# A change to a kernel

A Trainium2 kernel in Tile. Each change is traced through the code before it is run; then its result is given, and at the end why.

## The inputs

The reference program's inputs, by name, type and shape:

~~~text
L0_attn_x: float32 [4, 1024, 128]
L0_attn_qkv_w: float32 [128, 384]
L0_attn_qkv_b: float32 [384]
L0_attn_out_w: float32 [128, 128]
L0_attn_out_b: float32 [128]
L0_ffn_router_w: float32 [8, 128]
L0_ffn_rg: float32 [8, 128, 512]
L0_ffn_ru: float32 [8, 128, 512]
L0_ffn_rd: float32 [8, 512, 128]
L0_ffn_sg: float32 [128, 1024]
L0_ffn_su: float32 [128, 1024]
L0_ffn_sd: float32 [1024, 128]
L1_attn_ln_gamma: float32 [128]
L1_attn_ln_beta: float32 [128]
L1_attn_Wq: float32 [128, 128]
L1_attn_bq: float32 [128]
L1_attn_Wk: float32 [128, 128]
L1_attn_bk: float32 [128]
L1_attn_Wv: float32 [128, 128]
L1_attn_bv: float32 [128]
L1_attn_Wo: float32 [128, 128]
L1_attn_bo: float32 [128]
L1_attn_mu: float32 [1, 1, 1, 1]
L1_ffn_wqkv: float32 [2, 128, 1536]
L1_ffn_q_scale: float32 [2, 64]
L1_ffn_k_scale: float32 [2, 64]
L1_ffn_wo: float32 [2, 512, 128]
L1_ffn_ln_g: float32 [2, 128]
L1_ffn_ln_b: float32 [2, 128]
L1_ffn_w1: float32 [2, 128, 682]
L1_ffn_b1: float32 [2, 682]
L1_ffn_w2: float32 [2, 341, 128]
L1_ffn_b2: float32 [2, 128]
L2_attn_g: float32 [1]
L2_attn_uv_w: float32 [640, 128]
L2_attn_gamma: float32 [2, 128]
L2_attn_beta: float32 [2, 128]
L2_attn_w_rel: float32 [255]
L2_attn_o_w: float32 [128, 256]
L2_attn_res_scale: float32 [128]
L2_ffn_router_w: float32 [8, 128]
L2_ffn_wg: float32 [8, 128, 512]
L2_ffn_wu: float32 [8, 128, 512]
L2_ffn_wd: float32 [8, 512, 128]
L3_attn_Wq: float32 [128, 128]
L3_attn_Wk: float32 [128, 128]
L3_attn_Wv: float32 [128, 128]
L3_attn_Wb: float32 [16, 128]
L3_attn_Wo: float32 [128, 128]
L3_attn_conv_q: float32 [128, 4]
L3_attn_conv_k: float32 [128, 4]
L3_attn_conv_v: float32 [128, 4]
L3_attn_o_norm_w: float32 [8]
L3_ffn_W1: float32 [128, 512]
L3_ffn_b1: float32 [512]
L3_ffn_quantum_phases: float32 [512]
L3_ffn_quantum_weights_real: float32 [512]
L3_ffn_quantum_weights_imag: float32 [512]
L3_ffn_W2: float32 [512, 128]
L3_ffn_b2: float32 [128]
~~~

## The kernel

This version passes the check below. Parts that the changes do not touch are left out, as marked.

~~~python
from contextlib import ExitStack
from types import SimpleNamespace
import numpy as np
import concourse.bass as bass
import concourse.tile as tile
from concourse import mybir
from concourse._compat import with_exitstack
F32 = mybir.dt.float32
R = mybir.dt.float32r
I32 = mybir.dt.int32
U32 = mybir.dt.uint32
AF = mybir.ActivationFunctionType
ALU = mybir.AluOpType
AX = mybir.AxisListType
PSUM = bass.MemoryType.PSUM
DRAM = bass.MemoryType.DRAM
P = 128
B, L, D = 4, 1024, 128
T = B * L
W = 512
NT = T // W
TT = T // P
E, CAP = 8, 640
SLOTS = E * CAP
HID = 341
VW = 168
HCH = ((0, 128), (128, 128), (256, 85))
def _order_heads(w, perm):
    n = w.shape[0]
    return w.reshape(n, 16, 8)[:, :, list(perm)].reshape(n, 128)
def _pad_heads(w, one=0.0):
    n = w.shape[0]
    out = np.full((n, 16, 9), one, np.float32)
    out[:, :, :8] = w.reshape(n, 16, 8)
    return np.concatenate([out.reshape(n, 144), np.zeros((n, VW - 144), np.float32)], 1)
def _chunks(w):
    n = w.shape[0] // 128
    return w.reshape(n, 128, -1).transpose(1, 0, 2).reshape(128, -1)
def _constants():
    i = np.arange(128)
    f32 = np.float32
    cols = {
# ... lines 43 to 49 stand in the diff
        "down8": np.broadcast_to(8 - np.arange(8), (128, 8)),
        "base8": np.broadcast_to(CAP * np.arange(8), (128, 8)),
# ... lines 52 to 59 stand in the diff
        c = np.asarray(c, f32)
        const.append(c)
        at[name] = (n, c.shape[1])
        n += c.shape[1]
    pos = np.arange(L, dtype=f32)
    def angles(freq):
        return (pos[None, :] * freq[:, None].astype(f32)).astype(np.float64)
    a = angles((10000.0 ** (np.arange(0, 8, 2) / 8)).astype(f32))
    rot0 = np.stack(
        [np.tile(np.cos(a), (32, 1)), np.tile(np.concatenate([-np.sin(a), np.sin(a)]), (16, 1))], 1
    )
    half = np.arange(0, 64, 2, dtype=f32)
    inv = (f32(1.0) / (10000.0 ** (half / f32(64)).astype(np.float64)).astype(f32)).astype(f32)
    a = angles(inv)
# ... lines 74 to 82 stand in the diff
    )
    return np.concatenate(const, 1), at, rot0.astype(f32), rot1.astype(f32), rot2.astype(f32)
_EVEN, _ODD = [0, 2, 4, 6], [1, 3, 5, 7]
def _layout(i):
    f = {k: np.asarray(v) for k, v in i.items()}
    const, at, rot0, rot1, rot2 = _constants()
    out = {"const": const, "rot0": rot0, "rot1": rot1, "rot2": rot2}
    out["xT"] = f["L0_attn_x"].reshape(T, D).T
    vecs, where = [], {}
    def vec(name, v):
        v = np.asarray(v)
        where[name] = (sum(x.shape[1] for x in vecs), v.shape[1])
        vecs.append(v)
    col = lambda v: v.reshape(-1, 128).T
    w, bias = f["L0_attn_qkv_w"], f["L0_attn_qkv_b"]
    ab, ba = _EVEN + _ODD, _ODD + _EVEN
    out["l0_wqk"] = np.concatenate(
        [_order_heads(w[:, s : s + 128], p) for s in (0, 128) for p in (ab, ba)], 1
    )
    for n, x in enumerate("qk"):
        for y, p in (("a", ab), ("b", ba)):
            vec(f"l0_b{x}{y}", col(_order_heads(bias[128 * n : 128 * n + 128].reshape(1, 128), p)))
    out["l0_wv"] = _pad_heads(w[:, 256:])
    out["l0_bv"] = _pad_heads(bias[256:].reshape(1, 128), 1.0)
    out["l0_wo"] = f["L0_attn_out_w"]
    vec("l0_bo", col(f["L0_attn_out_b"]))
    out["l0_rw"] = f["L0_ffn_router_w"].T
    out["l0_sg"], out["l0_su"] = f["L0_ffn_sg"], f["L0_ffn_su"]
    out["l0_sd"] = _chunks(f["L0_ffn_sd"])
    out["l0_rg"], out["l0_ru"] = f["L0_ffn_rg"], f["L0_ffn_ru"]
    out["l0_rd"] = np.stack([_chunks(x) for x in f["L0_ffn_rd"]])
    vec("l1_g", col(f["L1_attn_ln_gamma"]))
    vec("l1_b", col(f["L1_attn_ln_beta"]))
    out["l1_wqk"] = np.concatenate([f["L1_attn_Wq"].T, f["L1_attn_Wk"].T], 1)
    vec("l1_bq", col(f["L1_attn_bq"]))
    vec("l1_bk", col(f["L1_attn_bk"]))
    out["l1_wv"] = _pad_heads(f["L1_attn_Wv"].T)
    out["l1_bv"] = _pad_heads(f["L1_attn_bv"].reshape(1, 128), 1.0)
# ... lines 121 to 135 stand in the diff
        b1[:, :HID] = f["L1_ffn_b1"][n].reshape(2, HID)
        vec(f"f1_b1{n}", col(b1))
        vec(f"f1_b2{n}", col(f["L1_ffn_b2"][n]))
    out["f1_wo"] = np.stack([_chunks(x) for x in f["L1_ffn_wo"]])
    out["f1_w1"] = f["L1_ffn_w1"]
    w2 = np.zeros((2, 384, 128), np.float32)
    w2[:, :HID] = f["L1_ffn_w2"]
    out["f1_w2"] = np.stack([_chunks(x) for x in w2])
    vec("l2_g", np.repeat(f["L2_attn_g"].reshape(1, 1), 128, 0))
    uv = f["L2_attn_uv_w"].T
    out["l2_uv"] = np.concatenate([uv, np.roll(uv[:, 512:], 64, 1)], 1)
    for name in ("gamma", "beta"):
        for n in range(2):
            v = f[f"L2_attn_{name}"][n]
            vec(f"l2_{name}{n}", col(v))
            vec(f"l2_{name}{n}t", col(np.roll(v, 64)))
    rel = f["L2_attn_w_rel"]
    out["l2_rel"] = np.concatenate([np.repeat(rel[-1:], 640), rel[::-1]]).reshape(1, -1)
    vec("l2_far", np.repeat(rel[-1:].reshape(1, 1), 128, 0))
    out["l2_ow"] = _chunks(f["L2_attn_o_w"].T)
    vec("l2_rs", col(f["L2_attn_res_scale"]))
    out["l2_rw"] = f["L2_ffn_router_w"].T
    out["l2_rg"], out["l2_ru"] = f["L2_ffn_wg"], f["L2_ffn_wu"]
    out["l2_rd"] = np.stack([_chunks(x) for x in f["L2_ffn_wd"]])
    out["l3_w"] = np.concatenate(
# ... lines 161 to 174 left out
def _bc(ap, axis, n):
    ap = ap.unsqueeze(axis)
    shape = list(ap.shape)
    shape[axis] = n
    return ap.to_broadcast(shape)
def _spread(k, rinv, n, w):
    nc = k.nc
    r = w.tile([P, 4, n, P // n], F32, name="spread_r")
    nc.gpsimd.tensor_copy(
        r.rearrange("p a n m -> p (a n) m"), _bc(rinv, 2, P // n)
    )
    ps = k.misc.tile([P, W], F32, name="misc")
    for i in range(4):
        nc.tensor.transpose(
            ps[:, i * P : (i + 1) * P], r[:, i].rearrange("p n m -> p (n m)"), k.ident
        )
    return ps
def _token_sums(k, sq, sel, n):
    nc = k.nc
    st = k.misc.tile([P, W], F32, name="misc")
    for i in range(4):
        nc.tensor.matmul(
            st[:, i * n : (i + 1) * n], sq[:, i * P : (i + 1) * P], sel, start=True, stop=True
        )
    return st[:, : 4 * n]
def _inv_std(k, sq, eps, w, sel=None, n=1):
    nc = k.nc
    st = _token_sums(k, sq, k.mean[:, 0:1] if sel is None else sel, n)
    r = w.tile([P, 4 * n], F32, name=f"inv{n}")
# ... lines 204 to 221 stand in the diff
    nc = k.nc
    s = w.tile([P, 4, P], F32, name="ln_s")
    nc.gpsimd.tensor_copy(s, _bc(r[:, 4 * t : 4 * t + 4], 2, P))
    ps = k.misc.tile([P, W], F32, name="misc")
    for i in range(4):
        nc.tensor.transpose(ps[:, i * P : (i + 1) * P], s[:, i], k.ident)
    return ps
def _layer_norm(k, second=None):
    nc, tc = k.nc, k.tc
    with tc.tile_pool(name="ln", bufs=3) as w, tc.tile_pool(
        name="ln_ps", bufs=5, space=PSUM
    ) as k.misc, tc.tile_pool(name="ln_st", bufs=1, space=PSUM) as sp:
        st = sp.tile([P, W], F32, name="ln_st")
        for t in range(NT):
            c = slice(t * W, (t + 1) * W)
            mean = k.misc.tile([P, W], F32, name="misc")
            nc.tensor.matmul(mean, k.mean, k.x[:, c], start=True, stop=True)
            nc.vector.tensor_tensor(k.xn[:, c], k.x[:, c], mean, ALU.subtract)
            sq = w.tile([P, W], F32, name="sq")
            nc.scalar.activation(sq, k.xn[:, c], AF.Square)
            for i in range(4):
                nc.tensor.matmul(
                    st[:, 4 * t + i : 4 * t + i + 1],
                    sq[:, i * P : (i + 1) * P],
# ... lines 246 to 250 left out
        nc.scalar.activation(k.inv, k.var, AF.Sqrt, bias=k.eps5)
        nc.vector.reciprocal(k.inv, k.inv)
        if second is not None:
            eps, gamma, beta, dst = second
# ... lines 255 to 274 left out
class _Steps:
    def __init__(self):
        self.queue = []
    def add(self, *gens):
        self.queue += gens
    def step(self):
        while self.queue:
            try:
                next(self.queue[0])
                return
            except StopIteration:
                self.queue.pop(0)
    def until(self, gen):
        while gen in self.queue:
# ... lines 289 to 292 left out
def _project_halves(k, wts, biases, rotary, xin, hl, ps, w, adder=None):
    nc = k.nc
    for part in range(2):
        for h in range(2):
            own = slice(h * W, (h + 1) * W)
# ... lines 298 to 311 left out
            hi, lo = w.tile([P, W], R, name="phi"), w.tile([P, W], R, name="plo")
# ... lines 313 to 321 left out
def _values(k, xin, wv, bv, v, ps):
    nc = k.nc
    for t in range(0, 8, 2):
        vp = ps()
# ... lines 326 to 331 left out
def _weigh(k, v, g, kc, pts, av, cols):
    for j in range(4):
        k.nc.tensor.matmul(
# ... lines 335 to 339 left out
            tile_position=(0, 32 * j),
# ... lines 341 to 359 left out
        o = w.tile([P, W], F32, name="oT")
# ... lines 361 to 364 left out
        nc.tensor.matmul(t, wo, o, start=True, stop=True)
# ... lines 366 to 368 left out
ENGINES = {mybir.EngineType.PE, mybir.EngineType.DVE, mybir.EngineType.Activation}
def _attention0(k, a):
# ... lines 371 to 373 left out
    with ExitStack() as s:
        pool = lambda name, bufs, **kw: s.enter_context(tc.tile_pool(name=name, bufs=bufs, **kw))
        wp = pool("w0", 1)
        wqk, wv, wo = k.load(wp, a["l0_wqk"]), k.load(wp, a["l0_wv"]), k.load(wp, a["l0_wo"])
        rot = k.load(wp, a["rot0"])
        bv = wp.tile([P, VW], F32, name="bv0")
        nc.sync.dma_start(bv, a["l0_bv"].to_broadcast([P, VW]))
        wts = [[wqk[:, (2 * m + n) * P : (2 * m + n + 1) * P] for n in range(2)] for m in range(2)]
# ... lines 382 to 389 left out
        vp, op, w, w1 = pool("v", 2), pool("o", 2), pool("aw", 2), pool("aw1", 1)
        pp = pool("p", 10)
        sp, mp = pool("s", 3, space=PSUM), pool("mx", 2, space=PSUM)
        avp = pool("av", 1, space=PSUM)
        two = lambda: mp.tile([P, 2, W], F32, name="mx")
        one = lambda: two()[:, 0, :]
# ... lines 396 to 399 left out
        def load(n):
            for part, dst in ((1, ks[n % NB]), (0, qs[n % NB])):
                src = _to_heads(k.hl[n // 4][part], n % 4)
                for i in range(2):
                    nc.sync.dma_start(
                        dst[64 * i : 64 * i + 32].bitcast(F32), src[i::2].rearrange("g r t -> r g t")
                    )
            for i in range(2):
                nc.sync.dma_start(
                    qs[n % NB][64 * i + 32 : 64 * i + 34].bitcast(F32),
                    k.zero[0:2].rearrange("p (g t) -> p g t", g=2),
                )
# ... lines 412 to 464 left out
        for _ in prepare(0):
# ... lines 466 to 469 left out
        for _ in _values(k, k.xn, wv, bv, v, two):
            pass
        s.enter_context(tc.manual_schedule(engines=ENGINES))
        most = maxima()
        for _ in range(32 + AHEAD):
            next(most)
        o = waiting = None
        for n in range(16):
# ... lines 478 to 492 left out
            for qh in range(2):
                av = None
                for kc in range(8):
                    pts = []
                    for half in range(2):
# ... lines 498 to 513 left out
                        if waiting is not None:
# ... lines 515 to 517 left out
                    def waiting(half, av=av, v=v, b=b, g=g, qh=qh, kc=kc, pts=pts, o=o):
# ... lines 519 to 537 left out
        for half in range(2):
            waiting(half)
        later.finish()
def _attention1(k, a):
    nc, tc = k.nc, k.tc
    LAG = 3
    with ExitStack() as s:
        pool = lambda name, bufs, **kw: s.enter_context(tc.tile_pool(name=name, bufs=bufs, **kw))
        wp = pool("w1", 1)
        wqk, wv, wo = k.load(wp, a["l1_wqk"]), k.load(wp, a["l1_wv"]), k.load(wp, a["l1_wo"])
# ... lines 548 to 551 left out
        wts = [[wqk[:, m * P : (m + 1) * P]] for m in range(2)]
        biases = [[k.vec("l1_b" + x)] for x in "qk"]
        xp, vp, op, w = pool("xl", 1), pool("v", 2), pool("o", 2), pool("aw", 2)
        hp, pp, ep = pool("heads", 2), pool("p", 18), pool("e", 4)
        big = pool("big", 3, space=PSUM)
        misc = pool("misc", 1, space=PSUM)
        avp = pool("av", 1, space=PSUM)
        two = lambda: big.tile([P, 2, W], F32, name="big")
        one = lambda: misc.tile([P, W], F32, name="misc")
        heads, values = {}, {}
# ... lines 562 to 568 left out
        def load(n):
            q, key = hp.tile([P, L], R, name="q32"), hp.tile([P, L], R, name="k32")
            for part, dst in ((1, key), (0, q)):
                src = _to_heads(k.hl[n // 4][part], n % 4)
                nc.sync.dma_start(dst.bitcast(F32), src.rearrange("h r t -> (h r) t"))
            heads[n] = q, key
        scale = 8.0**-0.5
        funcs = [(AF.Sigmoid, neg_mu), (AF.Exp, 0.0)]
        later = _Steps()
        for _ in prepare(0):
            pass
        load(0)
        s.enter_context(tc.manual_schedule(engines=ENGINES))
        o = None
        turn = 0
        waiting = []
        for n in range(16):
# ... lines 586 to 597 left out
            for qh in range(2):
                first = {}
                av = None
                for x in range(16):
                    kc = x % 8
                    for pair in range(2):
# ... lines 604 to 624 left out
                        if pair == 0 and waiting and (x < LAG or x >= 8 + LAG):
                            waiting.pop(0)()
# ... lines 627 to 646 left out
                    waiting.append(weigh)
        while waiting:
            waiting.pop(0)()
# ... lines 650 to 652 left out
    flat = lambda t: t.rearrange("p t e -> p (t e)")
    inside = k.misc.tile([P, W], F32, name="misc")
    nc.tensor.matmul(inside[:, : TT * E], k.before, flat(mask), start=True, stop=True)
    total = k.misc.tile([P, W], F32, name="misc")
# ... lines 657 to 673 left out
    part = pool.tile([P, E], F32, name="bis_part")
# ... lines 675 to 677 left out
        ps = k.misc.tile([P, W], F32, name="misc")
# ... lines 679 to 682 left out
    on = pool.tile([P, E], I32, name="bis_on")
# ... lines 684 to 700 left out
def _dispatch(k, rw, normed, by_weight, den_eps, keep, rows, buf):
    nc, tc = k.nc, k.tc
    got = []
    with tc.tile_pool(name="rt", bufs=1) as r, tc.tile_pool(name="rtw", bufs=2) as w, tc.tile_pool(
        name="rt_ps", bufs=4, space=PSUM
    ) as k.misc, tc.tile_pool(name="rt_lg", bufs=1, space=PSUM) as lp:
        xtok = rows.tile([P, TT, D], F32, name="xtok")
        for t in range(NT):
            ps = k.misc.tile([P, W], F32, name="misc")
# ... lines 710 to 722 left out
        one = r.tile([P, TT], F32, name="one")
# ... lines 724 to 735 left out
        down = _bc(k.down8, 1, TT)
# ... lines 737 to 771 left out
        for n in range(2):
# ... lines 773 to 780 left out
            back = keep.tile([P, TT], U32, name=f"back{n}")
# ... lines 782 to 797 left out
def _experts(k, wg, wu, wd, buf, res):
    nc, tc = k.nc, k.tc
    CH = CAP // P
    HALF = CAP // 2
    with tc.tile_pool(name="ew", bufs=2) as wp, tc.tile_pool(name="ex", bufs=2) as xp, tc.tile_pool(
        name="eps", bufs=1, space=PSUM
    ) as ps, tc.tile_pool(name="eps2", bufs=1, space=PSUM) as ps2:
        for e in range(E):
# ... lines 806 to 810 left out
            rows = xp.tile([P, CH, D], F32, name="rows")
            src = buf[e * CAP : (e + 1) * CAP, :].rearrange("(c p) d -> p c d", p=P)
            nc.sync.dma_start(rows, src)
            xT = xp.tile([P, CAP], F32, name="xT")
            tp = ps2.tile([P, 2, W], F32, name="rows_ps")
# ... lines 816 to 820 left out
            for f in range(4):
                cols = slice(f * P, (f + 1) * P)
                gp = ps.tile([P, 2, W], F32, name="gp")
                up = ps.tile([P, 2, W], F32, name="up")
                for n in range(2):
                    xs = xT[:, n * HALF : (n + 1) * HALF]
# ... lines 827 to 843 left out
            flat = out.rearrange("p c d -> p (c d)")
            nc.scalar.copy(flat[:, :W], op[:, 0, :])
            nc.scalar.copy(flat[:, W:], op[:, 1, :P])
            dst = res[e * CAP : (e + 1) * CAP, :].rearrange("(c p) d -> p c d", p=P)
            nc.sync.dma_start(dst, out)
def _collect(k, got, res, acc):
    nc, tc = k.nc, k.tc
    with tc.tile_pool(name="cl", bufs=6) as g, tc.tile_pool(name="cl_ps", bufs=2, space=PSUM) as ps:
        for t in range(NT):
            tp = ps.tile([P, W], F32, name="cl_tp")
# ... lines 854 to 873 left out
def _shared(k, a, acc):
    nc, tc = k.nc, k.tc
    with tc.tile_pool(name="sw", bufs=1) as wp, tc.tile_pool(name="sx", bufs=3) as xp, tc.tile_pool(
        name="s_ps", bufs=2, space=PSUM
    ) as ps, tc.tile_pool(name="so_ps", bufs=2, space=PSUM) as po:
        sg, su, sd = (k.load(wp, a["l0_" + n]) for n in ("sg", "su", "sd"))
        for t in range(NT):
            c = slice(t * W, (t + 1) * W)
            out = po.tile([P, W], F32, name="so")
            for f in range(8):
                cols = slice(f * P, (f + 1) * P)
                gp = ps.tile([P, W], F32, name="sgp")
                up = ps.tile([P, W], F32, name="sup")
                nc.tensor.matmul(gp, sg[:, cols], k.xn[:, c], start=True, stop=True)
                nc.tensor.matmul(up, su[:, cols], k.xn[:, c], start=True, stop=True)
                h = xp.tile([P, W], F32, name="sh")
                nc.scalar.activation(h, gp, AF.Silu)
                nc.vector.tensor_tensor(h, h, up, ALU.mult)
                nc.tensor.matmul(
                    out, sd[:, f * D : (f + 1) * D], h, start=f == 0, stop=f == 7
                )
            nc.vector.tensor_tensor(acc[:, c], acc[:, c], out, ALU.add)
            yield
def _together(*gens):
    for _ in range(NT):
        for g in gens:
            next(g)
    for g in reversed(gens):
        next(g, None)
def _layer0(k, a):
    _layer_norm(k)
    with k.tc.tile_pool(name="keep0", bufs=1) as keep:
        rw = k.load(keep, a["l0_rw"])
        with k.tc.tile_pool(name="rows0", bufs=1) as rows:
            got = _dispatch(k, rw, True, False, 0.0, keep, rows, k.buf[0])
# ... lines 909 to 1096 stand in the diff
    _local_layers(k, a)
def _gated(k, a):
    nc, tc = k.nc, k.tc
    S = 128.0
    with ExitStack() as s:
        pool = lambda name, bufs, **kw: s.enter_context(tc.tile_pool(name=name, bufs=bufs, **kw))
        wp = pool("gw", 1)
        uvw = k.load(wp, a["l2_uv"])
        ow = k.load(wp, a["l2_ow"])
        rot = wp.tile([P, 2, L], F32, name="rot2")
        nc.sync.dma_start(rot, a["rot2"])
        near = wp.tile([P, 2, W], F32, name="near")
        rel = a["l2_rel"]
        for j in range(2):
            band = bass.AP(rel.tensor, rel.offset + 256 - P * j, [[1, P], [1, W]])
            nc.sync.dma_start(near[:, j, :], band)
        far = wp.tile([P, 1], F32, name="far")
        nc.vector.tensor_scalar(far, k.vec("l2_far"), S**-0.5, None, ALU.mult)
        bp, kp, w = pool("gb", 2), pool("gk", 2), pool("gt", 2)
        k.big = pool("g_big", 2, space=PSUM)
        k.misc = pool("g_misc", 2, space=PSUM)
        accs = pool("g_acc", 1, space=PSUM)
        norm = wp.tile([P, TT], F32, name="gnorm")
        _unit_var(k, norm, w)
# ... lines 1121 to 1123 left out
        for b in range(B):
# ... lines 1125 to 1127 left out
            for half in range(2):
                own = slice(half * W, (half + 1) * W)
                src = k.xn[:, b * L + half * W : b * L + (half + 1) * W]
                rp = _spread_tile(k, norm, 2 * b + half, w)
# ... lines 1132 to 1135 left out
                    ps = k.big.tile([P, 2, W], F32, name="big")
# ... lines 1137 to 1147 left out
                ps = k.misc.tile([P, W], F32, name="misc")
# ... lines 1149 to 1157 left out
            qk = []
# ... lines 1159 to 1175 left out
            for half in range(2):
                own = slice(half * W, (half + 1) * W)
                kern = kp.tile([P, 8, W], F32, name="gkern")
                for jc in range(8):
                    ps = k.misc.tile([P, W], F32, name="misc")
# ... lines 1181 to 1191 left out
                acc = accs.tile([P, 2, W], F32, name="gacc")
# ... lines 1193 to 1203 left out
                ps = k.misc.tile([P, W], F32, name="misc")
# ... lines 1205 to 1214 left out
def _layer2(k, a):
    _layer_norm(k)
    with k.tc.tile_pool(name="keep2", bufs=1) as keep:
        rw = k.load(keep, a["l2_rw"])
        with k.tc.tile_pool(name="rows2", bufs=1) as rows:
# ... lines 1220 to 1234 left out
def _conv_heads(k, a, wl, q_d, k_d, v_d, b_d):
    nc, tc = k.nc, k.tc
    with tc.tile_pool(name="cv", bufs=2) as cp, tc.tile_pool(name="cvw", bufs=2) as w, tc.tile_pool(
        name="cv_ps", bufs=6, space=PSUM
    ) as k.misc:
        for b in range(B):
            for n, (name, dst) in enumerate((("q", q_d), ("k", k_d), ("v", v_d))):
                xp = cp.tile([P, L + 3], F32, name="cx")
                nc.vector.memset(xp[:, 0:3], 0.0)
                for half in range(2):
                    ps = k.misc.tile([P, W], F32, name="misc")
# ... lines 1246 to 1261 left out
                        sq = w.tile([P, W], F32, name="sq")
# ... lines 1263 to 1275 left out
                ps = k.misc.tile([P, W], F32, name="misc")
# ... lines 1277 to 1282 left out
def _delta_rule(k, q_d, k_d, v_d, b_d, o_d):
    nc, tc = k.nc, k.tc
    CH = 32
    N = L // CH
    HALF = slice(0, 64), slice(64, 128)
    with tc.tile_pool(name="di", bufs=1) as ip, tc.tile_pool(name="dw", bufs=2) as w:
        qc, kc = ip.tile([P, 8, L], F32, name="dq"), ip.tile([P, 8, L], F32, name="dk")
        vc, be = ip.tile([P, 4, L], F32, name="dv"), ip.tile([P, L], F32, name="dbe")
        oc = ip.tile([P, 4, L], F32, name="doc")
        heads = lambda t: t.rearrange("b (h d) t -> (b h) d t", d=8)
# ... lines 1293 to 1320 left out
        sm = ip.tile([P, CH - 1, 4, 8], F32, name="from_unit")
# ... lines 1322 to 1332 left out
        both = ip.tile([P, 2, CH - 1, 4, 8], F32, name="both")
# ... lines 1334 to 1363 left out
def _waves(k, a):
    nc, tc = k.nc, k.tc
    with tc.tile_pool(name="qw", bufs=1) as wp, tc.tile_pool(name="qx", bufs=2) as xp, tc.tile_pool(
        name="q_ps", bufs=3, space=PSUM
    ) as ps, tc.tile_pool(name="qo_ps", bufs=2, space=PSUM) as po:
        w1, w2 = k.load(wp, a["l3_w1"]), k.load(wp, a["l3_w2"])
# ... lines 1370 to 1409 left out
def _delta_out(k, wl, o_d, out):
    nc, tc = k.nc, k.tc
    with tc.tile_pool(name="do", bufs=3) as w, tc.tile_pool(name="do_ps", bufs=6, space=PSUM) as k.misc:
        sel = w.tile([P, 16], F32, name="sel_mean", bufs=1)
# ... lines 1414 to 1418 left out
            sq = w.tile([P, W], F32, name="sq")
# ... lines 1420 to 1422 left out
            ps = k.misc.tile([P, W], F32, name="misc")
# ... lines 1424 to 1427 left out
def _layer3(k, a, out):
    _layer_norm(k)
    with k.tc.tile_pool(name="w3", bufs=1) as wp:
# ... lines 1431 to 1436 left out
def kernel_body(ctx: ExitStack, tc: tile.TileContext, a, out, at, where):
    nc = tc.nc
    k = SimpleNamespace(nc=nc, tc=tc)
    one = ctx.enter_context(tc.tile_pool(name="one", bufs=1))
    dram = ctx.enter_context(tc.tile_pool(name="dram", bufs=1, space=DRAM))
    def load(pool, ap, name=None):
        t = pool.tile(list(ap.shape), F32, name=name or ap.tensor.name + "_sb")
        nc.sync.dma_start(t, ap)
        return t
    k.load = load
# ... lines 1447 to 1450 left out
    k.xn = one.tile([P, T], F32, name="xn")
# ... lines 1452 to 1456 left out
    k.vec = lambda name: vecs[:, where[name][0] : sum(where[name])]
    k.ones = one.tile([P, P], F32, name="ones")
    nc.vector.memset(k.ones, 1.0)
    k.mean = one.tile([P, P], F32, name="mean")
# ... lines 1461 to 1467 left out
    k.var, k.inv = one.tile([P, TT], F32, name="var"), one.tile([P, TT], F32, name="inv")
# ... lines 1469 to 1473 left out
    k.rows = [dram.tile([B, P, L], F32, name="rows_" + n) for n in "qkv"]
    k.rows += [dram.tile([B, 16, L], F32, name="rows_b"), dram.tile([B, P, L], F32, name="rows_o")]
    with tc.tile_pool(name="zero", bufs=1) as zp:
# ... lines 1477 to 1491 left out
    laid, at, where = _layout(inputs)
# ... lines 1493 to 1501 left out
~~~

## The check

Each version is built for the chip and then run in the instruction-level simulator with its race detector on. The run must end, and the outputs must be finite and agree with the reference within bounds. A version can fail by a data race, a semaphore race, a deadlock, NaN or inf, wrong values, a read of memory that it has not written, or a refusal by the build. The simulator fills memory that was never written with NaN and refuses most reads of bytes that still belong to an earlier tile. Tile gives a tile its slot at its first write; tiles of one tag take their slots in the order in which the code first writes them, while other ready work may be reordered; a deadlock over slots is found when the kernel is built. The race detector takes semaphore waits and drains, with what follows from them, as order. Queue order serves between TensorE's matmuls and transposes, except in the row-tile case below; on another engine it does not order a compute instruction's write after an earlier compute instruction's read, whatever the distance. It also counts as data races, when nothing orders them, two engines on one PSUM bank and 32-partition quadrant, reads included; two matmuls from different row tiles of one tiling mode into one bank and quadrant; and two Pool instructions in which different Q7 cores both read or both write the same 16 partitions, the cores being counted from each operand's start partition. A wait on an engine's compute instruction covers its earlier compute instructions. Most reads of SBUF or PSUM bytes last written under another tensor's name are refused, padding included.

## Change 1, to the kernel above

~~~diff
--- before.py
+++ after.py
@@ -43,7 +43,6 @@
         "ident": np.eye(128),
         "before": i[:, None] < i[None, :],
         "exch": i[:, None] + i[None, :] == 127,
-        "sel2": i[:, None] // 64 == np.arange(2),
         "odd": i[:, None] // 16 % 2,
         "sel16": i[:, None] // 8 == np.arange(16),
         "unit": np.repeat(np.eye(8).reshape(2, 32), 64, 0),
@@ -52,8 +51,10 @@
         "dump0": SLOTS + 2 * (i[:, None] + 128 * np.arange(TT)),
         "dump1": SLOTS + 2 * (i[:, None] + 128 * np.arange(TT)) + 1,
     }
-    back = 128 + i[:, None] - np.arange(256)[None, :]
+    back = 64 + i[:, None] % 64 - i[None, :]
     cols["band"] = np.where((back >= 0) & (back <= 64), 0.0, -1e30)
+    first = (i[:, None] < 64) & (i[None, :] < 64)
+    cols["band0"] = np.where(first, -1e30, cols["band"])
     const, at = [], {}
     n = 0
     for name, c in cols.items():
@@ -74,9 +75,10 @@
     base = ((half + f32(0.4 * 64)) / f32(1.4 * 64)).astype(np.float64)
     power = ((pos - L // 2) / f32(32)).astype(np.float64)
     scale = (base[:, None] ** power[None, :]).astype(f32).astype(np.float64)
-    c, s = np.tile(np.cos(a), (4, 1)), np.tile(np.concatenate([-np.sin(a), np.sin(a)]), (2, 1))
-    scale = np.tile(scale, (4, 1))
-    rot1 = np.stack([c * scale, s * scale, c / scale, s / scale], 1)
+    c, s = np.tile(np.cos(a), (2, 1)), np.concatenate([-np.sin(a), np.sin(a)])
+    scale = np.tile(scale, (2, 1))
+    rot1 = np.stack([8 * c * scale, 8 * s * scale, c / scale, s / scale])
+    rot1 = rot1.reshape(2, 2, 64, 8, 128).transpose(4, 3, 0, 1, 2)
     a = angles((10000.0 ** (np.arange(64) / 64)).astype(f32))
     rot2 = np.stack(
         [np.tile(np.cos(a), (2, 1)), np.concatenate([-np.sin(a), np.sin(a)])], 1
@@ -121,15 +123,10 @@
     out["l1_wo"] = f["L1_attn_Wo"].T
     vec("l1_bo", col(f["L1_attn_bo"]))
     vec("l1_mu", np.repeat(f["L1_attn_mu"].reshape(1, 1), 128, 0))
-    wqkv = f["L1_ffn_wqkv"]
-    turn = (np.arange(1024).reshape(16, 2, 32)[:, ::-1]).reshape(1024)
-    out["f1_wqkv"] = np.concatenate([wqkv, wqkv[:, :, turn]], 2)
+    out["f1_wqkv"] = f["L1_ffn_wqkv"]
+    q, k = f["L1_ffn_q_scale"], f["L1_ffn_k_scale"]
+    out["f1_s"] = np.concatenate([q, np.roll(q, 32, 1), k, np.roll(k, 32, 1)], 1)
     for n in range(2):
-        q, k = f["L1_ffn_q_scale"][n], f["L1_ffn_k_scale"][n]
-        vec(f"f1_qs{n}", col(np.tile(q, 2)))
-        vec(f"f1_qt{n}", col(np.tile(np.roll(q, 32), 2)))
-        vec(f"f1_ks{n}", col(np.tile(k, 2)))
-        vec(f"f1_kt{n}", col(np.tile(np.roll(k, 32), 2)))
         vec(f"f1_g{n}", col(f["L1_ffn_ln_g"][n]))
         vec(f"f1_b{n}", col(f["L1_ffn_ln_b"][n]))
         b1 = np.zeros((2, 384), np.float32)
@@ -204,18 +201,6 @@
     nc.scalar.activation(r, st, AF.Sqrt, bias=eps)
     nc.vector.reciprocal(r, r)
     return _spread(k, r, n, w)
-def _norm_tile(k, src, dst, eps, w, gamma=None, beta=None):
-    nc = k.nc
-    mean = k.misc.tile([P, W], F32, name="misc")
-    nc.tensor.matmul(mean, k.mean, src, start=True, stop=True)
-    cen = w.tile([P, W], F32, name="cen")
-    nc.vector.tensor_tensor(cen, src, mean, ALU.subtract)
-    sq = w.tile([P, W], F32, name="sq")
-    nc.scalar.activation(sq, cen, AF.Square)
-    r = _inv_std(k, sq, eps, w)
-    nc.vector.tensor_tensor(dst, cen, r, ALU.mult)
-    if gamma is not None:
-        nc.vector.tensor_scalar(dst, dst, gamma, beta, ALU.mult, ALU.add)
 def _flat(t):
     return t.rearrange("p t d -> p (t d)")
 def _spread_tile(k, r, t, w):
@@ -909,188 +894,344 @@
             _attention0(k, a)
         _experts(k, a["l0_rg"], a["l0_ru"], a["l0_rd"], k.buf[0], k.res[0])
         _together(_shared(k, a, k.x), _collect(k, got, k.res[0], k.x))
+class _Slots:
+    def __init__(self):
+        self.now, self.due = 0, {}
+    def after(self, n, fn):
+        self.due.setdefault(self.now + n, []).append(fn)
+    def step(self, fn=None):
+        for f in self.due.pop(self.now, []):
+            f()
+        if fn is not None:
+            fn()
+        self.now += 1
+    def run(self, *lists):
+        order = [((i + 0.5) / len(x), n, i) for n, x in enumerate(lists) for i in range(len(x))]
+        for _, n, i in sorted(order):
+            self.step(lists[n][i])
+def _local_chunk(k, e, n, b, half, prev):
+    nc, line = k.nc, e.line
+    z = SimpleNamespace()
+    wqkv, wo, w1, w2 = e.wts[n]
+    c0 = half * W
+    src = e.y[b] if n else k.xn[:, b * L : (b + 1) * L]
+    def shift(dst, cur, last):
+        nc.sync.dma_start(dst[:64], cur[:64])
+        nc.sync.dma_start(dst[64:, 1:], cur[64:, : W - 1])
+        if half:
+            nc.sync.dma_start(dst[64:, 0:1], last[64:])
+        else:
+            nc.gpsimd.memset(dst[64:, 0:1], 0.0)
+    def begin():
+        z.h = e.hp.tile([P, W], F32, name="lh")
+        shift(z.h, src[:, c0 : c0 + W], src[:, c0 - 1 : c0] if half else None)
+        z.qk = [e.qkp.tile([P, 2 * W], F32, name="lqk") for _ in range(4)]
+        z.n2 = e.sp.tile([P, 4, 16], F32, name="ln2")
+        z.va = e.vp.tile([P, 4, 8, 65], F32, name="lva")
+        nc.gpsimd.memset(z.va[:, :, :, 64:65], 1.0)
+    def project(t, part):
+        ps = e.ps()
+        own = slice(part * W, (part + 1) * W)
+        nc.tensor.matmul(ps, z.h[:, t * P : (t + 1) * P], wqkv[:, own], start=True, stop=True)
+        heads = ps.rearrange("p (h d) -> p h d", d=64)
+        if part == 2:
+            line.after(1, lambda: nc.scalar.copy(z.va[:, t, :, :64], heads))
+            return
+        sq = e.tp.tile([P, W], F32, name="lt")
+        r = [e.tp.tile([P, W], F32, name="lt") for _ in range(2)]
+        def turn():
+            nc.scalar.activation(sq, ps, AF.Square)
+            tab = e.tab[n][:, 4 * half + t, part]
+            nc.vector.tensor_tensor(
+                r[0].rearrange("p (h d) -> p h d", d=64), heads, _bc(tab[:, 0], 1, 8), ALU.mult
+            )
+            y = r[1].rearrange("p (h x d) -> p h x d", x=2, d=32)
+            xs = ps.rearrange("p (h x d) -> p h x d", x=2, d=32)
+            for x in range(2):
+                sel = tab[:, 1, 32 * x : 32 * x + 32]
+                nc.vector.tensor_tensor(y[:, :, x], xs[:, :, 1 - x], _bc(sel, 1, 8), ALU.mult)
+        def add():
+            nc.vector.tensor_reduce(
+                z.n2[:, t, 8 * part : 8 * part + 8],
+                sq.rearrange("p (h d) -> p h d", d=64),
+                AX.X,
+                ALU.add,
+            )
+            nc.gpsimd.tensor_tensor(z.qk[t][:, own], r[0], r[1], ALU.add)
+        line.after(1, turn)
+        line.after(2, add)
+    def front(t, part):
+        def fn():
+            if (t, part) == (0, 0):
+                begin()
+            project(t, part)
+        return fn
+    z.front = [front(t, part) for t in range(4) for part in range(3)]
+    def roots():
+        nc.scalar.activation(z.n2, z.n2, AF.Sqrt)
+        nc.vector.tensor_scalar(z.n2, z.n2, 1e-12, None, ALU.max)
+        nc.vector.reciprocal(z.n2, z.n2)
+        z.qT = e.qp.tile([P, 4, W], F32, name="lqT")
+        z.kT = e.qp.tile([P, 4, 64 + W], F32, name="lkT")
+        z.vs = e.vp.tile([P, 4, 8, 65], F32, name="lvs", bufs=1)
+        if half:
+            nc.sync.dma_start(z.kT[:, :, :64], prev.kb)
+            nc.sync.dma_start(z.vs[:64, 0], prev.va[64:, 3])
+        else:
+            nc.gpsimd.memset(z.kT[:, :, :64], 0.0)
+            nc.gpsimd.memset(z.vs[:64, 0], 0.0)
+        nc.sync.dma_start(z.vs[:64, 1:], z.va[64:, :3])
+        nc.sync.dma_start(z.vs[64:], z.va[:64])
+        unit(0)
+    def unit(t):
+        for part, eng in ((0, nc.vector), (1, nc.gpsimd)):
+            y = z.qk[t][:, part * W : (part + 1) * W].rearrange("p (h d) -> p h d", d=64)
+            eng.tensor_tensor(y, y, _bc(z.n2[:, t, 8 * part : 8 * part + 8], 2, 64), ALU.mult)
+    def turned(t, part):
+        def fn():
+            if part == 0 and t < 3:
+                unit(t + 1)
+            ps = e.ps()
+            for c in range(4):
+                at = part * W + c * P
+                nc.tensor.transpose(ps[:, c * P : (c + 1) * P], z.qk[t][:, at : at + P], k.ident)
+            dst = z.kT[:, :, 64 + t * P : 64 + (t + 1) * P] if part else z.qT[:, :, t * P : (t + 1) * P]
+            line.after(1, lambda: nc.scalar.copy(dst, ps.rearrange("p (c t) -> p c t", c=4)))
+            if part and t == 3 and half == 0:
+                z.kb = e.hp.tile([P, 4, 64], F32, name="lkb", bufs=1)
+                line.after(2, lambda: nc.sync.dma_start(z.kb, z.kT[:, :, W:]))
+        return fn
+    z.roots = roots
+    z.turned = [turned(t, part) for t in range(4) for part in range(2)]
+    units = [SimpleNamespace(t=t, g=g) for t in range(4) for g in range(2)]
+    o = {}
+    def scores(u):
+        def fn():
+            ps = e.ps()
+            for hp in range(2):
+                for i in range(2):
+                    at = slice((2 * hp + i) * P, (2 * hp + i + 1) * P)
+                    rows = slice(64 * i, 64 * i + 64)
+                    for x in range(2):
+                        c = u.t * P + 64 * x
+                        nc.tensor.matmul(
+                            ps[64 * x : 64 * x + 64, at],
+                            z.qT[rows, 2 * u.g + hp, c : c + 64],
+                            z.kT[rows, 2 * u.g + hp, c : c + P],
+                            start=True,
+                            stop=True,
+                            tile_position=(64 * i, 64 * x),
+                        )
+            u.s = e.smp.tile([P, 4, P], F32, name="lsm")
+            mx = e.sp.tile([P, 4], F32, name="lmx")
+            def less():
+                band = k.band0 if half == 0 and u.t == 0 else k.band
+                s = ps.rearrange("p (h j) -> p h j", h=4)
+                nc.vector.tensor_tensor(u.s, s, _bc(band, 1, 4), ALU.add)
+                nc.vector.tensor_reduce(mx, u.s, AX.X, ALU.max)
+                nc.vector.tensor_tensor(u.s, u.s, _bc(mx, 2, P), ALU.subtract)
+            line.after(1, less)
+            line.after(2, lambda: nc.scalar.activation(u.s, u.s, AF.Exp))
+        return fn
+    def weights(u):
+        def fn():
+            ps = e.ps()
+            for h in range(4):
+                nc.tensor.transpose(ps[:, h * P : (h + 1) * P], u.s[:, h], k.ident)
+            u.p = e.pp.tile([P, W], F32, name="lpT")
+            line.after(1, lambda: nc.scalar.copy(u.p, ps))
+        return fn
+    def values(u):
+        def fn():
+            ps = e.ps()
+            for h in range(4):
+                for x in range(2):
+                    nc.tensor.matmul(
+                        ps[64 * x : 64 * x + 64, 65 * h : 65 * h + 65],
+                        u.p[:, h * P + 64 * x : h * P + 64 * x + 64],
+                        (z.va if x else z.vs)[:, u.t, 4 * u.g + h],
+                        start=True,
+                        stop=True,
+                        tile_position=(0, 64 * x),
+                    )
+            if u.g == 0:
+                o[u.t] = e.op.tile([P, 8, 64], F32, name="lo")
+            r = e.sp.tile([P, 4], F32, name="lrs")
+            def divide():
+                s = ps[:, :260].rearrange("p (h d) -> p h d", d=65)
+                nc.vector.reciprocal(r, s[:, :, 64])
+                nc.vector.tensor_tensor(
+                    o[u.t][:, 4 * u.g : 4 * u.g + 4], s[:, :, :64], _bc(r, 2, 64), ALU.mult
+                )
+            line.after(1, divide)
+        return fn
+    def gather(t):
+        def fn():
+            if t == 0:
+                z.oT = e.otp.tile([P, 4, W], F32, name="loT")
+            ps = e.ps()
+            y = o[t].rearrange("p h d -> p (h d)")
+            for c in range(4):
+                nc.tensor.transpose(ps[:, c * P : (c + 1) * P], y[:, c * P : (c + 1) * P], k.ident)
+            dst = z.oT[:, :, t * P : (t + 1) * P]
+            line.after(1, lambda: nc.scalar.copy(dst, ps.rearrange("p (c t) -> p c t", c=4)))
+        return fn
+    z.soft = []
+    for i in range(len(units) + 4):
+        if i < 8:
+            z.soft.append(scores(units[i]))
+        if 0 <= i - 1 < 8:
+            z.soft.append(weights(units[i - 1]))
+        if 0 <= i - 2 < 8:
+            z.soft.append(values(units[i - 2]))
+        if i >= 4 and i % 2 == 0:
+            z.soft.append(gather((i - 4) // 2))
+    def down():
+        ps = e.ps()
+        for c in range(4):
+            nc.tensor.matmul(
+                ps, wo[:, c * D : (c + 1) * D], z.oT[:, c], start=c == 0, stop=c == 3
+            )
+        z.x1 = e.xp.tile([P, W], F32, name="lx1")
+        z.h1 = e.hp.tile([P, W], F32, name="lh1")
+        x = src[:, c0 : c0 + W]
+        if n:
+            x = e.tp.tile([P, W], F32, name="lt")
+            nc.sync.dma_start(x, src[:, c0 : c0 + W])
+        def add():
+            nc.vector.tensor_tensor(z.x1, x, ps, ALU.add)
+            shift(z.h1, z.x1, prev.x1[:, W - 1 :] if half else None)
+        line.after(1, add)
+    def centre():
+        ps = e.ps()
+        nc.tensor.matmul(ps, k.mean, z.h1, start=True, stop=True)
+        z.sq = e.tp.tile([P, W], F32, name="lt")
+        line.after(1, lambda: nc.vector.tensor_tensor(z.h1, z.h1, ps, ALU.subtract))
+        line.after(2, lambda: nc.scalar.activation(z.sq, z.h1, AF.Square))
+    def spread():
+        ps = e.ps()
+        for i in range(4):
+            nc.tensor.matmul(
+                ps[:, i : i + 1], z.sq[:, i * P : (i + 1) * P], k.mean[:, 0:1], start=True, stop=True
+            )
+        z.var = e.sp.tile([P, 4], F32, name="lvar")
+        line.after(1, lambda: nc.vector.tensor_copy(z.var, ps[:, :4]))
+    z.out1 = [down, None, None, None, centre, None, None, spread]
+    def stds():
+        nc.scalar.activation(z.var, z.var, AF.Sqrt, bias=k.eps5)
+        nc.vector.reciprocal(z.var, z.var)
+        z.s = e.tp.tile([P, 4, P], F32, name="lt")
+        nc.gpsimd.tensor_copy(z.s, _bc(z.var, 2, P))
+    def norm():
+        ps = e.ps()
+        for i in range(4):
+            nc.tensor.transpose(ps[:, i * P : (i + 1) * P], z.s[:, i], k.ident)
+        g = k.vec(f"f1_g{n}")
+        line.after(
+            1, lambda: nc.vector.scalar_tensor_tensor(z.h1, z.h1, g, ps, ALU.mult, ALU.mult)
+        )
+        z.hid = []
+    def up(c):
+        c0, m = HCH[c]
+        def fn():
+            ps = [e.ps() for _ in range(2)]
+            for part in range(2):
+                at = part * HID + c0
+                nc.tensor.matmul(ps[part][:m], w1[:, at : at + m], z.h1, start=True, stop=True)
+            ge = e.tp.tile([P, W], F32, name="lt")
+            z.hid.append(ge)
+            b1 = e.b1[n][:m]
+            def gate():
+                nc.scalar.activation(ge[:m], ps[1][:m], AF.Gelu, bias=b1[:, 3 + c : 4 + c])
+            def times():
+                nc.vector.scalar_tensor_tensor(
+                    ge[:m], ps[0][:m], b1[:, c : c + 1], ge[:m], ALU.add, ALU.mult
+                )
+            line.after(1, gate)
+            line.after(2, times)
+        return fn
+    def last():
+        ps = e.ps()
+        for c, (_, m) in enumerate(HCH):
+            nc.tensor.matmul(
+                ps, w2[:m, c * D : (c + 1) * D], z.hid[c][:m], start=c == 0, stop=c == 2
+            )
+        def add():
+            b2 = k.vec(f"f1_b2{n}")
+            y = e.tp.tile([P, W], F32, name="lt")
+            nc.vector.scalar_tensor_tensor(y, ps, b2, z.x1, ALU.add, ALU.add)
+            if n == 0:
+                nc.sync.dma_start(e.y[b][:, c0 : c0 + W], y)
+                return
+            acc = k.x[:, b * L + c0 : b * L + c0 + W]
+            nc.gpsimd.tensor_tensor(acc, acc, y, ALU.add)
+        line.after(1, add)
+    z.stds = stds
+    z.out2 = [norm, None, up(0), up(1), up(2), None, None, last]
+    return z
 def _local_layers(k, a):
     nc, tc = k.nc, k.tc
     with ExitStack() as s:
         pool = lambda name, bufs, **kw: s.enter_context(tc.tile_pool(name=name, bufs=bufs, **kw))
+        e = SimpleNamespace(line=_Slots())
         wp = pool("fw", 1)
-        rot = wp.tile([P, 4, L], F32, name="rot1")
-        nc.sync.dma_start(rot, a["rot1"])
-        wts = []
+        names = ("f1_wqkv", "f1_wo", "f1_w1", "f1_w2")
+        e.wts = [[k.load(wp, a[x][n], f"{x}{n}") for x in names] for n in range(2)]
+        e.hp, e.qkp, e.sp, e.vp = pool("lh", 2), pool("lqk", 5), pool("ls", 3), pool("lv", 2)
+        e.tp, e.qp, e.smp, e.pp = pool("lt", 10), pool("lqT", 1), pool("lsm", 3), pool("lpT", 2)
+        e.op, e.otp, e.xp = pool("lo", 2), pool("loT", 1), pool("lx1", 3)
+        psp = pool("lps", 8, space=PSUM)
+        e.ps = lambda: psp.tile([P, W], F32, name="lps")
+        dp = pool("ly", 1, space=DRAM)
+        e.y = [dp.tile([P, L], F32, name=f"ly{b}") for b in range(B)]
+        e.tab, e.b1 = [], []
         for n in range(2):
-            wts.append(
-                [
-                    k.load(wp, a[name][n], f"{name}{n}")
-                    for name in ("f1_wqkv", "f1_wo", "f1_w1", "f1_w2")
-                ]
-            )
-        xp, hp, ap, w = pool("fx", 2), pool("fh", 2), pool("fa", 1), pool("fw3", 2)
-        pw = pool("fp", 3)
-        k.big = pool("f_big", 2, space=PSUM)
-        k.misc = pool("f_misc", 2, space=PSUM)
-        tps = pool("f_tp", 1, space=PSUM)
-        ops = pool("f_o", 1, space=PSUM)
-        for b in range(B):
-            x = k.xn[:, b * L : (b + 1) * L]
-            for n in range(2):
-                out = xp.tile([P, L], F32, name="fx2")
-                _local_layer(k, n, wts[n], rot, x, out, xp, hp, ap, w, pw, tps, ops)
-                x = out
-            c = slice(b * L, (b + 1) * L)
-            nc.gpsimd.tensor_tensor(k.x[:, c], k.x[:, c], x, ALU.add)
-def _shift(k, x, hp):
-    h = hp.tile([P, L], F32, name="shifted")
-    k.nc.gpsimd.tensor_copy(h[:64, :], x[:64, :])
-    k.nc.vector.memset(h[64:, 0:1], 0.0)
-    k.nc.vector.tensor_copy(h[64:, 1:], x[64:, : L - 1])
-    return h
-def _local_layer(k, n, wts, rot, x, out, xp, hp, ap, w, pw, tps, ops):
-    nc = k.nc
-    wqkv, wo, w1, w2 = wts
-    h = _shift(k, x, hp)
-    v = ap.tile([P, 8, W], F32, name="lv")
-    for t in range(8):
-        ps = k.misc.tile([P, W], F32, name="misc")
-        nc.tensor.matmul(
-            ps, h[:, t * P : (t + 1) * P], wqkv[:, 1024:1536], start=True, stop=True
-        )
-        nc.scalar.copy(v[:, t, :], ps)
-    qT, kT = ap.tile([P, 4, L], F32, name="lq"), ap.tile([P, 4, L], F32, name="lk")
-    qn = ap.tile([P, 8, 8], F32, name="lqn")
-    for c in range(4):
-        for half in range(2):
-            own = slice(half * W, (half + 1) * W)
-            for part, dst in ((0, qT), (1, kT)):
-                ps = k.big.tile([P, 2, W], F32, name="big")
-                for m in range(2):
-                    at = m * 1536 + part * W + c * P
+            tab = wp.tile([P, 8, 2, 2, 64], F32, name=f"ltab{n}")
+            nc.sync.dma_start(tab, a["rot1"])
+            scale = wp.tile([P, 4 * 64], F32, name=f"lscale{n}")
+            nc.sync.dma_start(scale, a["f1_s"][n : n + 1].to_broadcast([P, 4 * 64]))
+            flat = tab.rearrange("p t a x d -> p t (a x d)")
+            nc.vector.tensor_tensor(flat, flat, _bc(scale, 1, 8), ALU.mult)
+            e.tab.append(tab)
+            b1 = wp.tile([P, 6], F32, name=f"lb1{n}")
+            ps = e.ps()
+            for part in range(2):
+                for c, (at, m) in enumerate(HCH):
+                    x = 3 * part + c
+                    at += part * HID
                     nc.tensor.matmul(
-                        ps[:, m, :], wqkv[:, at : at + P], h[:, own], start=True, stop=True
-                    )
-                sq = w.tile([P, W], F32, name="sq")
-                nc.scalar.activation(sq, ps[:, 0, :], AF.Square)
-                st = _token_sums(k, sq, k.sel2, 2)
-                t = [w.tile([P, W], F32, name=f"lrot{m}") for m in range(2)]
-                for m in range(2):
-                    scale = k.vec(f"f1_{'qk'[part]}{'st'[m]}{n}")
-                    nc.vector.scalar_tensor_tensor(
-                        t[m], ps[:, m, :], scale, rot[:, 2 * part + m, own], ALU.mult, ALU.mult
-                    )
-                if part == 0:
-                    nc.scalar.activation(
-                        qn[:, 4 * half : 4 * half + 4, 2 * c : 2 * c + 2],
-                        st.rearrange("p (i j) -> p i j", j=2),
-                        AF.Sqrt,
-                    )
-                    nc.gpsimd.tensor_tensor(dst[:, c, own], t[0], t[1], ALU.add)
-                else:
-                    nc.gpsimd.tensor_tensor(t[0], t[0], t[1], ALU.add)
-                    r = w.tile([P, 8], F32, name="lkn")
-                    nc.scalar.activation(r, st, AF.Sqrt)
-                    nc.vector.tensor_scalar(r, r, 1e-12, None, ALU.max)
-                    nc.vector.reciprocal(r, r)
-                    rp = _spread(k, r, 2, w)
-                    nc.vector.tensor_tensor(dst[:, c, own], t[0], rp, ALU.mult)
-    nc.vector.tensor_scalar(qn, qn, 1e-12, None, ALU.max)
-    nc.vector.reciprocal(qn, qn)
-    nc.vector.tensor_scalar(qn, qn, 8.0, None, ALU.mult)
-    o = ap.tile([P, 4, L], F32, name="lo")
-    for ph in range(2):
-        for hp2 in range(4):
-            acc = ops.tile([P, W], F32, name="lacc")
-            for pp in range(4):
-                p = 4 * ph + pp
-                k0 = 0 if p else P
-                keys = slice((p - 1) * P + k0, (p + 1) * P)
-                ps = k.big.tile([P, 2, W], F32, name="big")
-                for i in range(2):
-                    rows = slice(64 * i, 64 * i + 64)
-                    nc.tensor.matmul(
-                        ps[:, i, k0:256],
-                        qT[rows, hp2, p * P : (p + 1) * P],
-                        kT[rows, hp2, keys],
+                        ps[:m, x : x + 1],
+                        e.wts[n][2][:, at : at + m],
+                        k.vec(f"f1_b{n}"),
                         start=True,
                         stop=True,
-                        tile_position=(64 * i, 0),
                     )
-                sm = pw.tile([P, 2, 256], F32, name="lsm")
-                nc.vector.tensor_tensor(
-                    sm[:, :, k0:], ps[:, :, k0:256], _bc(k.band[:, k0:], 1, 2), ALU.add
-                )
-                mx = pw.tile([P, 2], F32, name="lmx")
-                rs = pw.tile([P, 2], F32, name="lrs")
-                nc.vector.tensor_reduce(mx, sm[:, :, k0:], AX.X, ALU.max)
-                scale = qn[:, p, 2 * hp2 : 2 * hp2 + 2]
-                nc.vector.scalar_tensor_tensor(mx, mx, -1.0, scale, ALU.mult, ALU.mult)
-                for i in range(2):
-                    nc.scalar.activation(
-                        sm[:, i, k0:],
-                        sm[:, i, k0:],
-                        AF.Exp,
-                        bias=mx[:, i : i + 1],
-                        scale=scale[:, i : i + 1],
-                        accum_out=rs[:, i : i + 1],
+                    nc.vector.tensor_tensor(
+                        b1[:m, x : x + 1], ps[:m, x : x + 1], k.vec(f"f1_b1{n}")[:m, x : x + 1], ALU.add
                     )
-                nc.vector.reciprocal(rs, rs)
-                for i in range(2):
-                    nc.vector.tensor_scalar(
-                        sm[:, i, k0:], sm[:, i, k0:], rs[:, i : i + 1], None, ALU.mult
-                    )
-                tp = tps.tile([P, 2, 2, P], F32, name="ltp")
-                pT = pw.tile([P, 2, 2, P], F32, name="lpT")
-                kcs = (0, 1) if p else (1,)
-                for i in range(2):
-                    for kc in kcs:
-                        nc.tensor.transpose(
-                            tp[:, i, kc, :], sm[:, i, kc * P : (kc + 1) * P], k.ident
-                        )
-                nc.scalar.copy(pT[:, :, kcs[0] :, :], tp[:, :, kcs[0] :, :])
-                for i in range(2):
-                    for kc in kcs:
-                        nc.tensor.matmul(
-                            acc[64 * i : 64 * i + 64, pp * P : (pp + 1) * P],
-                            v[:, p - 1 + kc, (2 * hp2 + i) * 64 : (2 * hp2 + i + 1) * 64],
-                            pT[:, i, kc, :],
-                            start=kc == kcs[0],
-                            stop=kc == 1,
-                            tile_position=(0, 64 * i),
-                        )
-            nc.vector.tensor_copy(o[:, hp2, ph * W : (ph + 1) * W], acc)
-    x1 = xp.tile([P, L], F32, name="fx1", bufs=1)
-    for half in range(2):
-        own = slice(half * W, (half + 1) * W)
-        ps = k.misc.tile([P, W], F32, name="misc")
-        for c in range(4):
-            nc.tensor.matmul(
-                ps, wo[:, c * D : (c + 1) * D], o[:, c, own], start=c == 0, stop=c == 3
-            )
-        nc.vector.tensor_tensor(x1[:, own], x[:, own], ps, ALU.add)
-    h = _shift(k, x1, hp)
-    b1 = k.vec(f"f1_b1{n}")
-    for half in range(2):
-        own = slice(half * W, (half + 1) * W)
-        _norm_tile(
-            k, h[:, own], h[:, own], k.eps5, w, k.vec(f"f1_g{n}"), k.vec(f"f1_b{n}")
-        )
-        down = ops.tile([P, W], F32, name="lacc")
-        for c, (c0, m) in enumerate(HCH):
-            ps = k.big.tile([P, 2, W], F32, name="big")
-            for part in range(2):
-                at = part * HID + c0
-                nc.tensor.matmul(
-                    ps[:m, part, :], w1[:, at : at + m], h[:, own], start=True, stop=True
-                )
-            ge = w.tile([P, W], F32, name="lge")
-            nc.scalar.activation(ge[:m], ps[:m, 1, :], AF.Gelu, bias=b1[:m, 3 + c : 4 + c])
-            nc.vector.scalar_tensor_tensor(
-                ge[:m], ps[:m, 0, :], b1[:m, c : c + 1], ge[:m], ALU.add, ALU.mult
-            )
-            nc.tensor.matmul(
-                down, w2[:m, c * D : (c + 1) * D], ge[:m], start=c == 0, stop=c == 2
-            )
-        nc.vector.scalar_tensor_tensor(
-            out[:, own], down, k.vec(f"f1_b2{n}"), x1[:, own], ALU.add, ALU.add
-        )
+            e.b1.append(b1)
+        s.enter_context(tc.manual_schedule(engines=ENGINES))
+        chunks, prev = [], None
+        for n in range(2):
+            for b in range(B):
+                for half in range(2):
+                    prev = _local_chunk(k, e, n, b, half, prev)
+                    chunks.append(prev)
+        none = SimpleNamespace(front=[], turned=[], soft=[], out1=[], out2=[])
+        none.roots = none.stds = lambda: None
+        at = lambda i: chunks[i] if 0 <= i < len(chunks) else none
+        line = e.line
+        for i in range(-1, len(chunks) + 1):
+            before, own, after = (at(i + d) for d in (-1, 0, 1))
+            line.run(own.soft, after.front, before.out1)
+            line.step()
+            line.step()
+            after.roots()
+            before.stds()
+            line.step()
+            line.run(after.turned, before.out2)
+        while line.due:
+            line.step()
 def _layer1(k, a):
     _layer_norm(k, (k.eps6, k.vec("l1_g"), k.vec("l1_b"), k.xl))
     _attention1(k, a)
~~~

### Trace

1. The diff, hunk by hunk.
- Constants: `sel2` goes. `band` becomes [128,128] with `back = 64 + i%64 - j`, and `band0` is new.
- `rot1` becomes token-major [128,8,2,2,64], with the factor 8 folded into the q tables.
- Layout: `f1_wqkv` loses the rolled copy (1536 columns remain). `f1_s` is new, [2,256]. Four vecs per layer go.
- `_norm_tile` is removed.
- `_Slots` and `_local_chunk` are new. `_local_layers` is rewritten with SBUF pools lh, lqk, ls, lv, lt, lqT, lsm, lpT, lo, loT, lx1, one PSUM pool `lps` of 8 slots of [P,W] fp32 (one bank each), DRAM tiles `ly{b}`, and `manual_schedule`.

2. Names. Names. `k.band0` must be set in binding lines that are left out; the diff does not touch them. A binding by a loop over `at` would cover both `band0` and the loss of `sel2`, but this cannot be seen.

3. SBUF space per partition, in bytes.
- Weights per layer: 6144 + 2048 + 2728 + 1536 = 12456, so about 25 K for two.
- tab 2×8192, scale 2×1024: 18.4 K.
- lh pool: lh 4096, lh1 4096, lkb 1024.
- lqk 5×4096 = 20480.
- lva 2×8320 plus lvs 8320 = 24960.
- lt 20480; lqT 8192 plus lkT 9216; lsm 6144; lpT 4096; lo 4096; loT 8192; lx1 6144; ls about 1 K.
- The sum is about 165 K. `k.xn` is 16 K and `k.x` has T columns as well, giving 197 K. The constants, `vecs` and the home of `k.xl` are left out. The Trainium skill ("SBUF — State Buffer") gives about 208 KiB usable, which is 213 K bytes. The total cannot be formed, and the margin is thin. PSUM is exactly 8 banks.

4. The setup of `b1`. Six matmuls with N=1 write `ps[:m, x:x+1]`, each with start=True, and VectorE reads the same `[:m]` range. For c=2, m=85, and the later read `e.b1[n][:m]` also uses m=85, so only written rows are read. TensorE and VectorE share the bank, but through one tile, where Tile serialises two engines.

5. Emission order for i=-1. `line.run([], front, [])` gives 12 steps, numbered 0 to 11. The last `add` belongs to (t=3, part=1) at step 10 and is due at 12. The copy of (3,2) is due at 12 as well. The two bare steps pop 12 and 13, so `z.n2` [P,4,16] is fully written before `roots`. `z.va[..., :64]` comes from the copies and column 64 from the memset, so the `vs` DMAs read written bytes.

6. Tag `lt` in `project`: each call with part 0 or 1 takes three tiles, whose last readers are emitted two steps later. About six are live against 10 slots. During `out2`, z.s, three `ge` tiles and y are live, which also fits. `lqk` holds four tiles against 5 slots; they are freed by `turned` before the next `front` writes.

7. `scores`, unit 0 (t=0, g=0). One `ps = e.ps()`, one bank, takes eight matmuls:
`for hp: for i: for x: matmul(ps[64x:64x+64, at], z.qT[rows,...], z.kT[rows,...], tile_position=(64*i, 64*x))`.
- hp=0, i=0, x=0: row tile 0, partitions 0–63, columns 0–127.
- hp=0, i=0, x=1: row tile 0, partitions 64–127, columns 0–127.
- hp=0, i=1, x=0: row tile 64, partitions 0–63, columns 128–255.
- hp=0, i=1, x=1: row tile 64, partitions 64–127, columns 128–255.
- hp=1 repeats this at columns 256–511, returning to row tile 0.
The first and third matmuls are both 64×64 tiles, so the tiling mode is the same. They come from row tiles 0 and 64, and both write quadrants 0 and 1 of the same bank.

8. Does anything order them? Both are TensorE instructions, and nothing from another engine lies between them: `less` is deferred by `line.after(1, less)` until all eight are emitted. Their columns are disjoint. Tile gives two TensorE instructions queue order only, and the check does not accept that across row tiles. The Trainium skill ("PSUM — Partial Sum Buffer") states that different row tiles may not use one bank at once, that software must synchronise them, and that this collision was measured. The removed code wrote `ps[:, i, k0:256]` of a [P,2,W] tile, so each row tile i had its own bank. That separation is gone, and no wait replaces it. This is a bank conflict in the first `scores` call, and again in each of the 8 units of all 16 chunks.

9. Are the operands of that call written? `z.qT` columns 0–511 come from `turned`. `z.kT[:, :, :64]` comes from a memset or `prev.kb`, and columns 64–575 from the copies. The largest read is c=448, c+128=576, which is in range. The last copy is due one step after `turned(3,1)`; `step` pops due work before `fn`, so it is emitted before `scores`. The tile positions match the operand start partitions 64i and 64x.

10. The order inside `soft`. `scores(u0)` is at soft position 0, `scores(u1)` at 1 and `weights(u0)` at 2. The Exp of u0 is due two steps after position 0 and is popped at or before `weights(u0)`. For later units the sequence is S(i), W(i-1), V(i-2), so W(i-1) sits four positions after S(i-1). At the end, V(7) is followed by `gather(3)`, and `divide` is popped first. All four `o[t]` are written before they are read.

11. Could slots deadlock at build? `lo` has 2 slots: o[0] is gathered at i=4, and o[2] is first written after V(4) at i=6. `lqT` and `lkT` have one slot, rewritten in `roots` and `turned` after `soft` of the previous chunk. `kb` carries the last keys across. `prev.va` is read in `roots`, and its slot is next needed in the following iteration's `front`. `lx1` has 3 slots and covers `prev.x1`. `lps` tiles live at most two steps, with at most two tiles per step, against 8 slots. No cycle appears in the printed lines.

12. `e.y[b]` is written by chunks 2b and 2b+1 of n=0, two iterations after their `front`. It is read by chunks 8+2b and up, which are emitted later.

13. Other matmuls and Pool work. `values` uses `tile_position=(0, 64*x)`: one row tile, with column tiles in different quadrants. The Pool instruction `memset(dst[64:, 0:1])` starts at partition 64, so cores 0–3 write partitions 64–127 as the check counts. The neighbouring `memset(z.va...)` has cores 4–7 writing those partitions, in another tile. This is a second possible race, met in `begin` of chunk 0. Either way the class is the same.

14. Weighing. The row-tile conflict of steps 7–8 follows from printed lines and holds on every schedule, as no semaphore wait stands between the i=0 and i=1 matmuls. The Pool pair of step 13 is possible and of the same kind. A refusal at build, for space or for the binding of `band0`, would come earlier, but it rests on lines left out. The forecast is a data race, a PSUM bank conflict in `scores` of the first chunk.

Verdict before the run: it fails with a data race (chance of passing: 8 in 100).

### Result

The version failed with a data race.

~~~text
PsumBankConflict: PSUM bank conflict (core 0): PE WRITE(lps_19310) and the earlier PE WRITE(lps_19310) both use PSUM bank 4, partitions 0-31, and nothing orders them: the earlier instruction is PE instruction #8227 and engine PE is only synchronized with PE instructions through #8202. PSUM collision: two Tensor Engine matmuls from different row tiles (stationary operands at SBUF partitions 0 and 64, tiling mode 64x64) write the same PSUM bank quadrant (partitions 0-63 and 0-63) without ordering. The PE array runs different row tiles of one tiling mode concurrently; on trn2 this is NRT error 1004 (PSUM_COLLISION) at 4 or more fp32 columns per matmul and silently wrong sums at 1-2 columns.
Prior Instruction I-19311 :  PE Matmult wait:S[Activation_49]>=2300 out=[dt.float32@lps_19310_set:[[512, 64], [1, 128]]] in=[dt.float32@lkT_19247_set:[[2304, 64], [1, 128]], dt.float32@lqT_19246_set:[[2048, 64], [1, 64]]] start_tensor_calc=True stop_tensor_calc=True tile_size=(64, 64) tile_position=(0, 0) 
Current Instruction I-19313 :  PE Matmult out=[dt.float32@lps_19310_set+128:[[512, 64], [1, 128]]] in=[dt.float32@lkT_19247_set+147456:[[2304, 64], [1, 128]], dt.float32@lqT_19246_set+131072:[[2048, 64], [1, 64]]] start_tensor_calc=True stop_tensor_calc=True tile_size=(64, 64) tile_position=(64, 0) 
~~~

## Trying a fix

Steps 7 and 8: matmuls I-19311 and I-19313, row tiles 0 and 64, both write `lps_19310`, bank 4, with no wait. A repair gives each row tile its own bank, as the removed code did. Step 13's offset Pool memset goes to VectorE.

~~~diff
--- before.py
+++ after.py
@@ -922,5 +922,5 @@
             nc.sync.dma_start(dst[64:, 0:1], last[64:])
         else:
-            nc.gpsimd.memset(dst[64:, 0:1], 0.0)
+            nc.vector.memset(dst[64:, 0:1], 0.0)
     def begin():
         z.h = e.hp.tile([P, W], F32, name="lh")
@@ -1008,13 +1008,13 @@
     def scores(u):
         def fn():
-            ps = e.ps()
+            ps = [e.ps() for _ in range(2)]
             for hp in range(2):
                 for i in range(2):
-                    at = slice((2 * hp + i) * P, (2 * hp + i + 1) * P)
+                    at = slice(hp * P, (hp + 1) * P)
                     rows = slice(64 * i, 64 * i + 64)
                     for x in range(2):
                         c = u.t * P + 64 * x
                         nc.tensor.matmul(
-                            ps[64 * x : 64 * x + 64, at],
+                            ps[i][64 * x : 64 * x + 64, at],
                             z.qT[rows, 2 * u.g + hp, c : c + 64],
                             z.kT[rows, 2 * u.g + hp, c : c + P],
@@ -1027,6 +1027,8 @@
             def less():
                 band = k.band0 if half == 0 and u.t == 0 else k.band
-                s = ps.rearrange("p (h j) -> p h j", h=4)
-                nc.vector.tensor_tensor(u.s, s, _bc(band, 1, 4), ALU.add)
+                heads = u.s.rearrange("p (h i) j -> p h i j", i=2)
+                for i in range(2):
+                    s = ps[i][:, : 2 * P].rearrange("p (h j) -> p h j", h=2)
+                    nc.vector.tensor_tensor(heads[:, :, i], s, _bc(band, 1, 2), ALU.add)
                 nc.vector.tensor_reduce(mx, u.s, AX.X, ALU.max)
                 nc.vector.tensor_tensor(u.s, u.s, _bc(mx, 2, P), ALU.subtract)
~~~

Each row tile now writes its own `lps` tile, and two live tiles never share a bank. `less` puts the heads back in the order 2*hp+i. At most two tiles start per step and are read within two steps, so about six of the eight slots are live and no slot deadlock is expected. No SBUF is added. The main risk is a second race hidden behind the first, in the chunks after this one. Chance of passing: 77 in 100.

The patched version passed the check.

The run confirms that one bank per row tile passes; the patched version was not run on a chip. The patch cures the fault and keeps the change. It gives up packing a unit's four heads into one bank: each unit takes two `lps` tiles, 256 of 512 columns used in each, and `less` adds the band in two VectorE instructions. The memset's move was not tested alone, so the race of step 13 is not proven. No other printed matmul of the change starts a row tile at partition 64.

## Why change 1 failed

The Trainium skill ("PSUM — Partial Sum Buffer") says that different row tiles may not access one PSUM bank at the same time; it reports error 1004 at four or more fp32 columns per matmul. These matmuls write 128 columns, so a chip is expected to report that error (not run). Before the change, index `i` of the [P, 2, W] tile chose both the row tile and the bank.

The trace in hindsight. The forecast was right, and steps 7 and 8 decided it. Step 10 is false in one count: "W(i-1) sits four positions after S(i-1)" holds for units 2, 3 and 5. Units 1 and 7 have 3 (positions 1 and 4, 20 and 23), units 4 and 6 have 5 (positions 9 and 14, 16 and 21). Exp, due after two steps, is still emitted first. Steps 2 and 3 rested on left-out lines; the build went through, so the binding of `k.band0`, the space and step 11's slots are settled. The Pool memset of step 13 is not in the message; the patched version moves it to VectorE.

To carry over. When a rewrite packs matmuls of one tiling mode with different row values of `tile_position` into one PSUM tile, check whether they share a bank and quadrant. Disjoint columns and TensorE queue order do not separate row tiles; where they share both, the check accepts separate banks, separate quadrants, a wait or an explicit drain.
